# A change to a kernel

A Trainium2 kernel in raw Bass. Each change is traced through the code before it is run; then its result is given, and at the end why.

## The inputs

From the reference program:

~~~python
kernel_name = 'mk_macaron_d1_jaxref_r4_1d248c'
_drawn_inputs = setup_inputs
def setup_inputs(seed: int=0):
    np.random.seed(seed)
    _w = jnp.asarray
    def _L0_attn_setup():
        import jax, jax.numpy as jnp
        import numpy as np
        import math
        B, S, D = (4, 512, 256)
        H = 16
        HD = D // H
        DL = 64
        LAMBDA_DECAY = 0.01
        key = jax.random.key(seed)
        ks = jax.random.split(key, 8)
        sc = lambda fan_in: 1.0 / math.sqrt(fan_in)
        return {'x': jax.random.normal(ks[0], (B, S, D), dtype=jnp.float32), 'W_q': jax.random.normal(ks[1], (D, D), dtype=jnp.float32) * sc(D), 'W_k': jax.random.normal(ks[2], (D, D), dtype=jnp.float32) * sc(D), 'W_v': jax.random.normal(ks[3], (D, D), dtype=jnp.float32) * sc(D), 'W_o': jax.random.normal(ks[4], (D, D), dtype=jnp.float32) * sc(D), 'W_down_kv': jax.random.normal(ks[5], (D, DL), dtype=jnp.float32) * sc(D), 'W_up_k': jax.random.normal(ks[6], (DL, D), dtype=jnp.float32) * sc(DL), 'W_up_v': jax.random.normal(ks[7], (DL, D), dtype=jnp.float32) * sc(DL)}
    _L0_attn_in = _L0_attn_setup()
    def _L0_ffn_setup():
        import jax, jax.numpy as jnp
        import numpy as np
        EMBED = 256
        NUM_EXPERTS = 8
        TOP_K = 2
        key = jax.random.key(seed)
        ks = jax.random.split(key, 6)
        scale = EMBED ** (-0.5)
        return {'x': jax.random.normal(ks[0], (4, 1024, EMBED), jnp.float32), 'router_w': jax.random.normal(ks[1], (EMBED, NUM_EXPERTS), jnp.float32) * scale, 'router_b': jnp.zeros((NUM_EXPERTS,), jnp.float32), 'we_gate': jax.random.normal(ks[2], (NUM_EXPERTS, EMBED, EMBED), jnp.float32) * scale, 'we_up': jax.random.normal(ks[3], (NUM_EXPERTS, EMBED, EMBED), jnp.float32) * scale, 'we_down': jax.random.normal(ks[4], (NUM_EXPERTS, EMBED, EMBED), jnp.float32) * scale}
    _L0_ffn_in = _L0_ffn_setup()
    _d = {'L0_attn_x': _L0_attn_in['x'], 'L0_attn_W_q': _L0_attn_in['W_q'], 'L0_attn_W_k': _L0_attn_in['W_k'], 'L0_attn_W_v': _L0_attn_in['W_v'], 'L0_attn_W_o': _L0_attn_in['W_o'], 'L0_attn_W_down_kv': _L0_attn_in['W_down_kv'], 'L0_attn_W_up_k': _L0_attn_in['W_up_k'], 'L0_attn_W_up_v': _L0_attn_in['W_up_v'], 'L0_ffn_router_w': _L0_ffn_in['router_w'], 'L0_ffn_router_b': _L0_ffn_in['router_b'], 'L0_ffn_we_gate': _L0_ffn_in['we_gate'], 'L0_ffn_we_up': _L0_ffn_in['we_up'], 'L0_ffn_we_down': _L0_ffn_in['we_down']}
    _x0 = _d['L0_attn_x']
    _d['L0_attn_x'] = jax.random.normal(jax.random.fold_in(jax.random.key(seed), 1), (16, 1024, 256), dtype=_x0.dtype)
    del _x0
    return _d
def setup_inputs(seed=0):
    import zlib
    import numpy as np
    out = dict(_drawn_inputs(seed))
    spreads = {'L0_ffn_router_b': (0.0, 0.1)}
    factors = {}
    for name, (base, spread) in spreads.items():
        noise = np.random.default_rng([zlib.crc32(name.encode()), seed]).standard_normal(out[name].shape)
        drawn = base * np.exp(spread * noise) if base else spread * noise
        out[name] = jnp.asarray(drawn.astype(out[name].dtype))
    for name, factor in factors.items():
        out[name] = (out[name] * factor).astype(out[name].dtype)
    return out
~~~

## The kernel

This version passes the check below. Parts that the changes do not touch are left out, as marked.

~~~python
import concourse.bass as bass
from concourse import mybir
from contextlib import ExitStack
import numpy as np
F32 = mybir.dt.float32
BF16 = mybir.dt.bfloat16
F32R = mybir.dt.float32r
I32 = mybir.dt.int32
U32 = mybir.dt.uint32
ACT = mybir.ActivationFunctionType
ALU = mybir.AluOpType
AX = mybir.AxisListType
D = 256
S = 1024
H = 16
HD = 16
DL = 64
E = 8
LAM = 0.01
EPS = 1e-5
NS = 10
FAR = (float(np.exp(LAM * S / 4)), float(np.exp(-LAM * S / 4)))
NP = 12
NR = 3
class Queue:
    def __init__(self, sem):
        self.sem, self.n, self.items, self.seen, self.hold = sem, 0, [], {}, []
    def do(self, f, *after, mark=True):
        waits = []
        after, self.hold = [*self.hold, *after], []
        for tok in after:
            if tok is None:
                continue
            s, v, key = tok
            if self.seen.get(key, 0) < v:
                self.seen[key] = v
                waits.append((s, v))
        tok = None
        if mark:
            self.n += 1
            tok = (self.sem, self.n, id(self.sem))
        self.items.append((waits, f, (self.sem, 1) if mark else None))
        return tok
    def dma(self, stream, out, in_, *after):
        self.do(lambda e: e.dma_start(out, in_), *after, mark=False)
        waits, f, _ = self.items[-1]
        self.items[-1] = (waits, f, (stream.sem, 16))
        return stream.count()
    def last(self):
        return (self.sem, self.n, id(self.sem)) if self.n else None
    def run(self, eng):
        for waits, f, inc in self.items:
            for s, v in waits:
                eng.wait_ge(s, v)
            ins = f(eng)
            if inc:
                ins.then_inc(*inc)
class Stream:
    def __init__(self, sem):
        self.sem, self.n = sem, 0
    def count(self):
        self.n += 16
        return self.last()
    def last(self):
        return (self.sem, self.n, id(self.sem)) if self.n else None
class Core:
    def __init__(self, nc, ctx):
        self.nc, self.ctx, self.streams = nc, ctx, []
        self.pe, self.dve, self.act, self.pool, self.sp = (
            Queue(self.sem(n)) for n in ("s_pe", "s_dve", "s_act", "s_pool", "s_sp"))
        ps = ctx.enter_context(nc.psum_tensor("psum", [128, 4096], F32))
        self.bank = [ps[:, 512 * i:512 * i + 512] for i in range(8)]
        self.A = self.bank[0:4]
        self.T = self.bank[4:7]
        self.V = self.bank[7]
        self.a_n = 0
        self.a_free = [None] * len(self.A)
    def sem(self, name):
        return self.ctx.enter_context(self.nc.semaphore(name))
    def stream(self, name):
        self.streams.append(Stream(self.sem(name)))
        return self.streams[-1]
    def unit(self, fill, use):
        self.empty(*self.filled(fill), use)
    def filled(self, fill):
        i = self.a_n % len(self.A)
        self.a_n += 1
        return i, fill(self.A[i], self.a_free[i])
    def empty(self, i, tok, use):
        self.a_free[i] = use(self.A[i], tok)
    def meet(self):
        at = [q.last() for q in (self.pe, self.dve, self.act, self.pool, self.sp)]
        at += [s.last() for s in self.streams]
        for q in (self.pe, self.dve, self.act, self.pool, self.sp):
            q.hold = at
    def mm(self, out, lhsT, rhs, *after, start=True, stop=True, mark=True):
        return self.pe.do(lambda e: e.matmul(out, lhsT, rhs, start=start, stop=stop), *after, mark=mark)
    def tr(self, out, in_, ident, *after, mark=True):
        return self.pe.do(lambda e: e.transpose(out, in_, ident), *after, mark=mark)
CAP = 16512
CB = CAP // 128
NBLK = 264
HALVES = ((0, 0), (0, 1), (1, 0)) * 2
class Ring:
    def __init__(self, banks):
        self.banks, self.n, self.free = banks, 0, [None] * len(banks)
    def take(self):
        i = self.n % len(self.banks)
        self.n += 1
        return i, self.banks[i], self.free[i]
def moe(c, NT, xin, out, xs, ys, cst, w, begin, tag, tables=None):
    nc, pe, dve, act, pool, sp = c.nc, c.pe, c.dve, c.act, c.pool, c.sp
    ctx = ExitStack()
    def sb(name, shape, dt=F32):
        return ctx.enter_context(nc.sbuf_tensor(tag + name, shape, dt))
    wgu = [sb(f"wgu{i}", [128, 2, E * 512], F32R) for i in range(2)]
    wdn = [sb(f"wdn{i}", [128, 2, E * D], F32R) for i in range(2)]
    wst = sb("wst", [128, 2, 2, D])
    rw = sb("rw", [128, 2, E])
    rb = sb("rb", [128, E])
    ident = sb("ident", [128, 128])
    tri = sb("tri", [128, 128], BF16)
    ones = sb("ones", [128, 128], BF16)
    trif = sb("trif", [128, 128])
    misc = sb("misc", [128, 8 + 8 + 1])
    iota8, ecap, iotap = misc[:, 0:8], misc[:, 8:16], misc[:, 16:17]
    jf = sb("jf", [1, NBLK])
    zero = sb("zero", [128, D])
    P = sb("P", [128, NT, 2])
    EX = sb("EX", [128, NT, 2])
    M = sb("M", [128, NT, 2])
    XB, Z = 8, 4
    X = sb("X", [128, XB, 4, D])
# ... lines 134 to 140 left out
    m8 = sb("m8", [128, Z, 4, 8])
    i8 = sb("i8", [128, Z, 4, 8], U32)
    OH = sb("OH", [128, Z, 4, 2, E])
    O = sb("O", [128, Z, 4, E], BF16)
    base = sb("base", [128, 2, E])
    rk = sb("rk", [128, Z, 4, E])
    pr = sb("pr", [128, Z, 4, 2, E])
    idx = sb("idx", [128, XB, 4, 2], U32)
    s_w, s_pad = (c.stream(tag + n) for n in ("w", "pad"))
    s_ld = [c.stream(f"{tag}ld{i}") for i in range(XB)]
    s_sc = [c.stream(f"{tag}sc{i}") for i in range(XB)]
    def dv(f, *after):
        return dve.do(f, *after)
    ldc = None
    for dst, src in ((ident[:], cst["ident"]), (trif[:], cst["tri"]), (misc[:], cst["misc"]), (jf[:], cst["jf"]),
                     (rw[:], w["rw"].rearrange("(k p) n -> p k n", p=128)),
                     (rb[:], w["rb"].rearrange("(o n) -> o n", o=1).to_broadcast([128, E]))):
        ldc = sp.dma(s_w, dst, src, *begin)
    k1 = dv(lambda e: e.tensor_copy(tri[:], trif[:]), ldc)
    k2 = dv(lambda e: e.memset(ones[:], 1.0))
    k3 = dv(lambda e: e.memset(zero[:], 0.0))
    bt = dv(lambda e: e.tensor_copy(base[:, 0, :], ecap), ldc)
    setup = bt
    xv = xin.rearrange("(g t p) d -> g p t d", p=128, t=4)
    ov = None if tables else out.rearrange("(g t p) d -> g p t d", p=128, t=4)
    NG = NT // 4
    ring = Ring(c.bank)
    okd = {}
    scat = {}
    loads = {}
    def load(g):
        loads[g] = sp.dma(s_ld[g % XB], X[:, g % XB], xv[g], scat.get(g - XB))
    for g in range(min(XB, NG)):
        load(g)
    tb = {}
    bts = [bt]
    def route(g):
        z, xb = g % Z, g % XB
        zb = g % 2
        pz = tb.get(g - Z)
        for t in range(4):
            a = dv(lambda e, t=t, z=z, xb=xb: e.bn_stats(st[:, z, t, :], X[:, xb, t, :]), loads[g], pz)
        for t in range(4):
            a2 = dv(lambda e, t=t, z=z: e.bn_aggr(mv[:, z, t, :], st[:, z, t, :]), a)
        a = dv(lambda e, z=z: e.tensor_scalar_add(ve[:, z, :], mv[:, z, :, 1], EPS), a2)
        yield
        q = act.do(lambda e, z=z: e.activation(sq[:, z, :], ve[:, z, :], ACT.Sqrt), a, pz)
        yield
        a = dv(lambda e, z=z: e.reciprocal(rs[:, z, :], sq[:, z, :]), q)
        a = dv(lambda e, z=z: e.tensor_tensor(sq[:, z, :], rs[:, z, :], rs[:, z, :], ALU.mult), a)
        a = dv(lambda e, z=z: e.tensor_tensor(sq[:, z, :], sq[:, z, :], ve[:, z, :], ALU.mult), a)
        a = dv(lambda e, z=z: e.tensor_scalar(sq[:, z, :], sq[:, z, :], -0.5, 1.5, ALU.mult, ALU.add), a)
        a = dv(lambda e, z=z: e.tensor_tensor(rs[:, z, :], rs[:, z, :], sq[:, z, :], ALU.mult), a)
        for t in range(4):
# ... lines 195 to 210 left out
        okd[g] = tok
        yield
        a = ring.free[i] = dv(lambda e, z=z, bank=bank: e.tensor_tensor(
            lg[:, z], bank[:, 0:32].rearrange("p (t e) -> p t e", t=4),
            rb[:].rearrange("p (o e) -> p o e", o=1).to_broadcast([128, 4, E]), ALU.add), tok)
        for t in range(4):
            b1 = dv(lambda e, t=t, z=z: e.max(m8[:, z, t, :], lg[:, z, t, :]), a)
        for t in range(4):
            b2 = dv(lambda e, t=t, z=z: e.max_index(i8[:, z, t, :], m8[:, z, t, :], lg[:, z, t, :]), b1)
        dv(lambda e, z=z, g=g: e.tensor_copy(M[:, 4 * g:4 * g + 4, :], m8[:, z, :, 0:2]), b1)
        b3 = dv(lambda e, z=z, g=g: e.tensor_copy(EX[:, 4 * g:4 * g + 4, :], i8[:, z, :, 0:2]), b2)
        b4 = dv(lambda e, z=z, g=g: e.tensor_tensor(
            OH[:, z], EX[:, 4 * g:4 * g + 4, :].rearrange("p t (k o) -> p t k o", o=1).to_broadcast([128, 4, 2, E]),
            iota8.rearrange("p (a b e) -> p a b e", a=1, b=1).to_broadcast([128, 4, 2, E]), ALU.is_equal), b3)
        b5 = dv(lambda e, z=z: e.tensor_tensor(O[:, z], OH[:, z, :, 0, :], OH[:, z, :, 1, :], ALU.add), b4, tb.get(("pe", g - Z)))
        yield
        i, bank, free = ring.take()
        r4 = bank[:, 0:32].rearrange("p (t e) -> p t e", t=4)
        c.mm(r4, tri[:], O[:, z], b5, free, k1, k2, start=True, stop=False)
        for t in range(3):
            c.mm(r4[:, t + 1:4, :], ones[:], O[:, z, t:t + 1, :].to_broadcast([128, 3 - t, E]), start=False, stop=(t == 2))
        for t in range(4):
            tok = c.mm(bank[:, 32:40], ones[:], O[:, z, t, :], start=(t == 0), stop=(t == 3))
        tb[("pe", g)] = tok
        yield
        b6 = dv(lambda e, z=z, zb=zb, r4=r4: e.tensor_tensor(
            rk[:, z], r4, base[:, zb].rearrange("p (o e) -> p o e", o=1).to_broadcast([128, 4, E]), ALU.add), tok, bts[0])
        bts[0] = ring.free[i] = dv(lambda e, zb=zb, bank=bank: e.tensor_tensor(base[:, 1 - zb], base[:, zb], bank[:, 32:40], ALU.add),
                               b6)
        b7 = dv(lambda e, z=z: e.tensor_tensor(
            pr[:, z], OH[:, z], rk[:, z].rearrange("p t (o e) -> p t o e", o=1).to_broadcast([128, 4, 2, E]), ALU.mult), b6)
        b8 = dv(lambda e, z=z, g=g: e.tensor_reduce(P[:, 4 * g:4 * g + 4, :], pr[:, z], op=ALU.add, axis=AX.X), b7)
        b9 = dv(lambda e, g=g, xb=xb: e.tensor_copy(idx[:, xb], P[:, 4 * g:4 * g + 4, :]), b8, scat.get(g - XB))
        tb[g] = b9
        for t in range(4):
            for k in range(2):
                pool.do(lambda e, t=t, k=k, xb=xb: e.indirect_dma_start(
                    xs, bass.IndirectOffsetOnAxis(ap=idx[:, xb, t, k:k + 1], axis=0), X[:, xb, t, :], None),
                    b9, k3, *(begin if g == 0 else ()), mark=False)
                wts, f, _ = pool.items[-1]
                pool.items[-1] = (wts, f, (s_sc[xb].sem, 16))
                scat[g] = s_sc[xb].count()
    s_ws = [c.stream(f"{tag}ws{i}") for i in range(2)]
    wfree = [None, None]
    wl = None
    def high(i, ld, dst):
        return act.do(lambda e: e.activation(dst[0], wst[:, i], ACT.Copy), ld)
    def low(i, hi, dst):
        lo = dv(lambda e: e.tensor_tensor(dst[1], wst[:, i], dst[0].bitcast(F32), ALU.subtract), hi)
        wfree[i] = lo
        return lo
# ... lines 262 to 266 left out
    def weights():
        def fetch(i):
            return sp.dma(s_ws[i % 2], wst[:, i % 2], shares[i][0].rearrange("(k p) n -> p k n", p=128), wfree[i % 2], *begin)
        nxt = fetch(0)
        for i, (_s, dst) in enumerate(shares):
            ld, nxt = nxt, None
            if wlow:
                wlow.pop()()
            if i + 1 < len(shares):
                nxt = fetch(i + 1)
            hi = high(i % 2, ld, dst)
            wlow.append(lambda i=i, hi=hi, dst=dst: low(i % 2, hi, dst))
            yield
        wlow.pop()()
    wgen = weights()
    live = {}
    for g in range(NG + 4):
        while len(loads) < NG and len(loads) - XB in scat:
            load(len(loads))
        if g < NG:
            live[g] = route(g)
        for back, steps in ((4, 1), (2, 2), (3, 2), (1, 1), (0, 2)):
            if 0 <= g - back < NG:
                for _s in range(steps):
                    next(live[g - back], None)
        next(wgen, None)
    for _s in wgen:
        pass
    wl = dve.last()
    bt = bts[0]
    zf = NG % 2
    cnt = sb("cnt", [128, E])
    nbi = sb("nbi", [128, E], I32)
    nb = sb("nb", [128, E])
    bend = sb("bend", [128, E])
    ysh = sb("ysh", [128, E])
    dl = sb("dl", [128, E])
    tot = sb("tot", [128, 1])
    padf = sb("padf", [128, E])
    padi = sb("padi", [128, E], U32)
    jt = sb("jt", [1, 4, NBLK])
    tabE = sb("tabE", [1, NBLK], I32)
    tabR = sb("tabR", [1, NBLK], I32)
    G = sb("G", [128, NT, 2])
    T1 = sb("T1", [128, NT, 2])
    yi = sb("yi", [128, NT, 2], U32)
    a = dv(lambda e: e.tensor_scalar(padf[:], base[:, zf], iotap, None, ALU.add), bt)
    padr = dv(lambda e: e.tensor_copy(padi[:], padf[:]), a)
    for x in range(E):
        pool.do(lambda e, x=x: e.indirect_dma_start(
            xs, bass.IndirectOffsetOnAxis(ap=padi[:, x:x + 1], axis=0), zero[:], None), padr, mark=False)
        wts, f, _ = pool.items[-1]
        pool.items[-1] = (wts, f, (s_pad.sem, 16))
        pads = s_pad.count()
    scattered = [s.last() for s in s_sc] + [pads]
    a = dv(lambda e: e.tensor_tensor(cnt[:], base[:, zf], ecap, ALU.subtract), bt)
    a = dv(lambda e: e.tensor_scalar_add(cnt[:], cnt[:], 127.0), a)
    a = dv(lambda e: e.tensor_copy(nbi[:], cnt[:]), a)
    a = dv(lambda e: e.tensor_single_scalar(nbi[:], nbi[:], 7, ALU.arith_shift_right), a)
    a = dv(lambda e: e.tensor_copy(nb[:], nbi[:]), a)
    a = dv(lambda e: e.tensor_copy(bend[:, 0:1], nb[:, 0:1]), a)
    for x in range(1, E):
        a = dv(lambda e, x=x: e.tensor_tensor(bend[:, x:x + 1], bend[:, x - 1:x], nb[:, x:x + 1], ALU.add), a)
    dv(lambda e: e.tensor_scalar_add(tot[:], bend[:, E - 1:E], -1.0), a)
    a = dv(lambda e: e.tensor_tensor(ysh[:], bend[:], nb[:], ALU.subtract), a)
    a = dv(lambda e: e.tensor_scalar_mul(ysh[:], ysh[:], 128.0), a)
    a = dv(lambda e: e.tensor_tensor(ysh[:], ysh[:], ecap, ALU.subtract), a)
    a = dv(lambda e: e.tensor_scalar(dl[:], nb[:], -1.0, float(CB), ALU.mult, ALU.add), a)
    a = dv(lambda e: e.tensor_scalar(jt[:, 0], jf[:], tot[0:1, :], None, ALU.min), a)
    dv(lambda e: e.tensor_copy(jt[:, 2], jt[:, 0]), a)
    a = dv(lambda e: e.memset(jt[:, 1], 0.0))
    for x in range(E - 1):
        a = dv(lambda e, x=x: e.tensor_scalar(jt[:, 3], jt[:, 0], bend[0:1, x:x + 1], None, ALU.is_ge), a)
        dv(lambda e: e.tensor_tensor(jt[:, 1], jt[:, 1], jt[:, 3], ALU.add), a)
        a = dv(lambda e, x=x: e.scalar_tensor_tensor(jt[:, 2], jt[:, 3], dl[0:1, x:x + 1], jt[:, 2], ALU.mult, ALU.add), a)
        a = dve.last()
    dv(lambda e: e.tensor_scalar_mul(jt[:, 3], jt[:, 2], 1.0), a)
    a = dve.last()
    dv(lambda e: e.tensor_copy(tabE[:], jt[:, 1]), a)
    tabs = dv(lambda e: e.tensor_copy(tabR[:], jt[:, 3]), a)
    after = {}
    def results():
        a = tabs
        for x in range(E):
            a = dv(lambda e, x=x: e.tensor_scalar(T1[:], EX[:], float(x), ysh[:, x:x + 1], ALU.is_equal, ALU.mult), a, dve.last())
            a = dv(lambda e: e.tensor_tensor(P[:], P[:], T1[:], ALU.add), a)
        rows = dv(lambda e: e.tensor_copy(yi[:], P[:]), a)
        a = dv(lambda e: e.tensor_tensor(G[:, :, 1], M[:, :, 1], M[:, :, 0], ALU.subtract), a)
        a = act.do(lambda e: e.activation(G[:, :, 1], G[:, :, 1], ACT.Exp), a)
        a = dv(lambda e: e.tensor_scalar(T1[:, :, 0], G[:, :, 1], 2.0, 2.0, ALU.mult, ALU.add), a, rows)
        a = dv(lambda e: e.reciprocal(G[:, :, 0], T1[:, :, 0]), a)
        gates = dv(lambda e: e.tensor_tensor(G[:, :, 1], G[:, :, 1], G[:, :, 0], ALU.mult), a)
        after["rows"], after["gates"] = rows, gates
        if tables:
            sp.dma(s_w, tables[0], yi[:], rows)
            sp.dma(s_w, tables[1], G[:], gates)
    NX, NYB = 8, 6
    xb_ = X[:].rearrange("p a b d -> p (a b) d")
    xg, yb, sg, hb = xb_[:, 0:NX], xb_[:, NX:NX + NYB], xb_[:, 14:16], xb_[:, 16:18]
    xgT = sb("xgT", [128, 3, 2, 256], F32R)
    hT = sb("hT", [128, 2, 2, 256], F32R)
    s_xg = [c.stream(f"{tag}xg{i}") for i in range(NX)]
    s_yo = [c.stream(f"{tag}yo{i}") for i in range(NYB)]
    bk = c.bank
    tx = Ring([bk[0], bk[1]])
# ... lines 372 to 377 left out
    dwn = {}
    ydone = {}
    pe_regs = {}
    quiet = [tabs, act.last(), pe.last(), *scattered]
    def xload(j):
        def f(e):
            r = e.value_load(tabR[0:1, j:j + 1], min_val=0, max_val=8 * CB - 1)
            return e.dma_start(xg[:, j % NX], xs[bass.ds(r * 128, 128), :])
        sp.do(f, tabs, *quiet, n_tr.get(j - NX), mark=False)
        wts, f, _ = sp.items[-1]
        sp.items[-1] = (wts, f, (s_xg[j % NX].sem, 16))
        xl[j] = s_xg[j % NX].count()
    def trx(j):
        i, bank, free = tx.take()
        for k in range(2):
            tok = c.tr(bank[:, 128 * k:128 * k + 128], xg[:, j % NX, 128 * k:128 * k + 128], ident[:], xl[j], free, *quiet)
        n_tr[j] = tok
        hi = act.do(lambda e: e.activation(xgT[:, j % 3, 0], bank[:, 0:256], ACT.Copy), tok, gud.get(j - 3))
        tx.free[i] = xtd[j] = dv(lambda e: e.tensor_tensor(
            xgT[:, j % 3, 1], bank[:, 0:256], xgT[:, j % 3, 0].bitcast(F32), ALU.subtract), hi, gud.get(j - 3))
    def gate_up(j):
        def f(e):
            r = e.value_load(tabE[0:1, j:j + 1], min_val=0, max_val=E - 1)
            rE[j] = r
            return None
        pe.do(f, tabs, mark=False)
        i, bank, free = gu.take()
        for k, (p, q) in enumerate(HALVES):
            tok = pe.do(lambda e, k=k, p=p, q=q, bank=bank: e.matmul(
                bank, xgT[:, j % 3, p, 128 * (k // 3):128 * (k // 3) + 128], wgu[q][:, k // 3, bass.ds(rE[j] * 512, 512)],
                start=(k == 0), stop=(k == 5)), xtd[j], free, wl)
        gud[j] = tok
        a = act.do(lambda e: e.activation(sg[:, j % 2], bank[:, 0:256], ACT.Silu), tok, hd.get(j - 2), quiet[2])
        hd[j] = gu.free[i] = dv(lambda e: e.tensor_tensor(hb[:, j % 2], sg[:, j % 2], bank[:, 256:512], ALU.mult), a,
                                trh.get(j - 2))
    def trh_(j):
        i, bank, free = th.take()
        for k in range(2):
            tok = c.tr(bank[:, 128 * k:128 * k + 128], hb[:, j % 2, 128 * k:128 * k + 128], ident[:], hd[j], free)
        trh[j] = tok
        hi = dv(lambda e: e.tensor_copy(hT[:, j % 2, 0], bank[:, 0:256]), tok, dwn.get(j - 2))
        th.free[i] = htd[j] = dv(lambda e: e.tensor_tensor(
            hT[:, j % 2, 1], bank[:, 0:256], hT[:, j % 2, 0].bitcast(F32), ALU.subtract), hi)
    def down(j):
        i, bank, free = yk.take()
        for k, (p, q) in enumerate(HALVES):
            tok = pe.do(lambda e, k=k, p=p, q=q, bank=bank: e.matmul(
                bank[:, 0:D], hT[:, j % 2, p, 128 * (k // 3):128 * (k // 3) + 128], wdn[q][:, k // 3, bass.ds(rE[j] * D, D)],
                start=(k == 0), stop=(k == 5)), htd[j], free)
        dwn[j] = tok
        eng = act
        cp = lambda e: e.activation(yb[:, j % NYB], bank[:, 0:D], ACT.Copy)
        a = yk.free[i] = eng.do(cp, tok, s_yo[j % NYB].last())
        ydone[j] = sp.dma(s_yo[j % NYB], ys[128 * j:128 * j + 128, :], yb[:, j % NYB], a)
    NB = min(NBLK, 2 * NT + 8)
    for j in range(min(NX, NB)):
        xload(j)
    trx(0)
    trx(1)
    for j in range(NB + 2):
        if j < NB:
            gate_up(j)
        if j == 4:
            results()
        if 1 <= j < NB + 1:
            trh_(j - 1)
        if j + 2 < NB:
            trx(j + 2)
        if j >= 2:
            down(j - 2)
        if j + NX < NB:
            xload(j + NX)
    if tables:
        ctx.close()
        return [s.last() for s in (s_w, *s_yo)]
    yall = [s.last() for s in s_yo]
    quiet = [dve.last(), act.last(), pe.last()]
    CBF = 3
    Xc = X[:, 0:CBF]
    Y = sb("Y", [128, CBF, 8, D])
    s_cl = [c.stream(f"{tag}cl{i}") for i in range(CBF)]
    s_cg = [c.stream(f"{tag}cg{i}") for i in range(CBF)]
    s_co = [c.stream(f"{tag}co{i}") for i in range(CBF)]
    last = {}
    for g in range(NG):
        z = g % CBF
        ld = sp.dma(s_cl[z], Xc[:, z], xv[g], *quiet, *yall, s_co[z].last())
        for t in range(4):
            for k in range(2):
                pool.do(lambda e, t=t, k=k, g=g, z=z: e.indirect_dma_start(
                    Y[:, z, 2 * t + k, :], None, ys[0:128 * NB, :],
                    bass.IndirectOffsetOnAxis(ap=yi[:, 4 * g + t, k:k + 1], axis=0)), *yall, after["rows"], last.get(g - CBF), mark=False)
                wts, f, _ = pool.items[-1]
                pool.items[-1] = (wts, f, (s_cg[z].sem, 16))
                got = s_cg[z].count()
        for t in range(4):
            a = dv(lambda e, t=t, z=z, g=g: e.scalar_tensor_tensor(
                Xc[:, z, t], Y[:, z, 2 * t], G[:, 4 * g + t, 0:1], Xc[:, z, t], ALU.mult, ALU.add), ld, got, after["gates"])
        for t in range(4):
            a2 = dv(lambda e, t=t, z=z, g=g: e.scalar_tensor_tensor(
                Xc[:, z, t], Y[:, z, 2 * t + 1], G[:, 4 * g + t, 1:2], Xc[:, z, t], ALU.mult, ALU.add), a)
        last[g] = a2
        sp.dma(s_co[z], ov[g], Xc[:, z], a2)
    ctx.close()
    return [s.last() for s in s_co]
def attention(c, B, x0, ys, tables, x1, x2, parts, mdram, cst, w):
    nc, pe, dve, act, pool, sp = c.nc, c.pe, c.dve, c.act, c.pool, c.sp
    ctx = ExitStack()
    def sb(name, shape, dt=F32):
        return ctx.enter_context(nc.sbuf_tensor("at_" + name, shape, dt))
    qst = sb("qst", [99, NS, 2, S], BF16)
    kst = sb("kst", [99, NS, 2, S], BF16)
    P = sb("P", [128, NP, 512])
    NSD = 40
    Sd = sb("Sd", [128, NSD, 128])
    V = sb("V", [128, 2, 8, H, 17])
    XR = sb("XR", [128, 8, D])
# ... lines 495 to 498 left out
    OT = sb("OT", [128, 8, D])
    OF = sb("OF", [128, 2, 512])
# ... lines 501 to 533 left out
    def fold(a):
        return a.rearrange("(k p) n -> p k n", p=128)
# ... lines 536 to 547 left out
        def fill(bank, free, i=i):
            for j in range(2):
                t = c.tr(bank[:, 128 * j:128 * j + 128], wk[:, i, 128 * j:128 * j + 128], ident[:],
                         wsum, loaded, free)
            return t
        def use(bank, tok, i=i):
            fT[i] = dve.do(lambda e: e.tensor_copy(
                Ou[:, 0].rearrange("p (j i q) -> p j i q", j=2, i=2)[:, :, i, :],
                bank[:, 0:256].rearrange("p (j q) -> p j q", j=2)), tok, wsum)
            return fT[i]
        c.unit(fill, use)
    def fill_wkv(bank, free):
        for i in range(2):
            for j in range(2):
                t = c.mm(bank[:, i * DL:(i + 1) * DL], Ou[:, 0, 256 * j + 128 * i:256 * j + 128 * i + 128],
                         wd[:, j, :], fT[0], fT[1], free, start=(j == 0), stop=(j == 1))
        return t
    def use_wkv(bank, tok):
        return dve.do(lambda e: e.tensor_copy(wkv[:], bank[:, 0:128].rearrange("p (k n) -> p k n", k=2)), tok)
    c.unit(fill_wkv, use_wkv)
    setup = dve.last()
# ... lines 569 to 572 left out
    xl = {}
    def xload(b, *after):
        sp.dma(s_x, XR[:], x0[b].rearrange("(t p) d -> p t d", p=128), *after)
        sp.dma(s_x, yib[:], tables[0][:, 8 * b:8 * b + 8, :], added.get(b - 1))
        xl[b] = sp.dma(s_x, gab[:], tables[1][:, 8 * b:8 * b + 8, :], added.get(b - 1))
        return xl[b]
    added, x1s = {}, {}
    rows = xT[:].rearrange("p k (t d) -> p (k t) d", d=D)
    def combine(b):
        ld = xload(b) if b == 0 else xl[b]
        for half in range(2):
            for t in range(4):
                for k in range(2):
                    pool.do(lambda e, t=t, k=k, half=half: e.indirect_dma_start(
                        rows[:, 2 * t + k, :], None, ys,
                        bass.IndirectOffsetOnAxis(ap=yib[:, 4 * half + t, k:k + 1], axis=0)),
                        ld, prepd.get(b - 1), added.get(b), mark=False)
                    wts, f, _ = pool.items[-1]
                    pool.items[-1] = (wts, f, (s_y.sem, 16))
                    got = s_y.count()
            for _s in range(20):
                yield
            a = None
            for k in range(2):
                for t in range(4):
                    tt = 4 * half + t
                    a = dve.do(lambda e, t=t, tt=tt, k=k: e.scalar_tensor_tensor(
                        XR[:, tt, :], rows[:, 2 * t + k, :], gab[:, tt, k:k + 1], XR[:, tt, :], ALU.mult, ALU.add),
                        got, ld, dve.last() if k and not t else None)
                    if t == 3:
                        yield
            added[b] = a
        x1s[b] = sp.dma(s_x1, x1[b].rearrange("(t p) d -> p t d", p=128), XR[:], added[b])
        for _s in range(3):
            yield
# ... lines 608 to 616 left out
        a2 = act.do(lambda e: e.activation(sq[:], ve[:], ACT.Sqrt), a)
# ... lines 618 to 633 left out
                def fill(bank, free, ch=ch, k=k):
                    for t in range(4):
                        tok = c.tr(bank[:, 128 * t:128 * t + 128], XR[:, 4 * ch + t, 128 * k:128 * k + 128],
                                   ident[:], xn, free)
                    return tok
                def use(bank, tok, ch=ch, k=k):
                    xTd[ch] = act.do(lambda e: e.activation(xT[:, k, 512 * ch:512 * ch + 512], bank[:], ACT.Copy),
                                     tok, added[b], prepd.get(b - 1))
                    return xTd[ch]
# ... lines 643 to 647 left out
            def fill(bank, free, ch=ch):
                for k in range(2):
                    tok = c.mm(bank[0:DL, :], wkv[:, k, :], xT[:, k, 512 * ch:512 * ch + 512], xTd[ch], setup, free,
                               start=(k == 0), stop=(k == 1))
                return tok
            def use(bank, tok, ch=ch):
                latd[ch] = act.do(lambda e: e.activation(lat[:, 512 * ch:512 * ch + 512], bank[0:DL, :], ACT.Copy), tok)
                return latd[ch]
# ... lines 656 to 669 left out
                    def use(bank, tok):
                        prev = st_pool.get("q")
                        for v in range(2):
                            st_pool["f"] = act.do(lambda e, v=v, far=far: e.activation(
                                qf[:, v], bank[:], ACT.Copy, scale=far[v]), tok, prev)
                        return st_pool["f"]
# ... lines 676 to 700 left out
            def fill(bank, free):
                for j in range(2):
                    t = 2 * t2 + j
                    tok = c.mm(bank[:, 256 * j:256 * j + 256], lat[:, 128 * t:128 * t + 128], wuv[:], latd[t // 4], free)
                return tok
            def use(bank, tok):
                vdone[b] = act.do(lambda e, t2=t2, b=b: e.activation(
                    V[:, b % 2, 2 * t2:2 * t2 + 2, :, 0:16],
                    bank[:].rearrange("p (t h d) -> p t h d", t=2, h=H), ACT.Copy), tok, vread.get(b - 2))
                return vdone[b]
# ... lines 711 to 718 left out
    NH = B * H
# ... lines 720 to 797 left out
        def turn():
            def fill(bank, free):
                mt = c.tr(bank[0:8, 0:128], m[:, z, :], ident[:], mdone[n], free)
                mreadpe[n] = mt
                return mt
            def use(bank, tok):
                t0[0] = dve.do(lambda e: e.tensor_scalar_mul(mT[:, y], bank[0:8, 0:128], -1.0), tok)
                return t0[0]
            c.unit(fill, use)
        def split():
            t1 = dve.do(lambda e: e.tensor_copy(mp[:, y, 0, :], mT[:, y]), t0[0], wrote.get(n - 2))
            t2 = dve.do(lambda e: e.tensor_tensor(mT[:, y], mT[:, y], mp[:, y, 0, :], ALU.subtract), t1)
            t3 = dve.do(lambda e: e.tensor_copy(mp[:, y, 1, :], mT[:, y]), t2)
            t0[1] = dve.do(lambda e: e.tensor_tensor(mp[:, y, 2, :], mT[:, y], mp[:, y, 1, :], ALU.subtract), t3)
        def send():
            wrote[n] = sp.dma(s_m[y], mdram[z], mp[:, y], t0[1], mrow.get(n - 4))
            for v in range(2):
                mrow[n] = sp.dma(s_mr[s], qst[96:99, s, v, :].rearrange("c (t q) -> c t q", q=128),
                                 mdram[z].rearrange("t c q -> c t q"), wrote[n], free_of(n))
        return [turn, split, send]
    def free_of(n):
        return tdone[(n - NS) // 4] if n >= NS else None
# ... lines 820 to 875 left out
    def normed(g, qh, ev):
        b = g // 4
        def fill(bank, free):
            for t in range(4):
                tok = c.tr(bank[:, 128 * t:128 * t + 128], Ou[:, qh, 128 * t:128 * t + 128], ident[:], ev, free)
            wfold[("o", qh)] = tok
            oread.add((g + 1, qh))
            return tok
# ... lines 884 to 897 left out
        resl = {}
        def resload(tt):
            r = tt % NR
            resl[tt] = sp.dma(s_res[r], res[:, r, :], x1[b, 128 * tt:128 * tt + 128, :], x1s[b], s_yr[r].last())
        for tt in range(NR):
# ... lines 903 to 905 left out
                def fill(bank, free):
                    for t in range(4):
                        tok = c.tr(bank[:, 128 * t:128 * t + 128], OT[:, 4 * ch + t, 128 * k:128 * k + 128],
                                   ident[:], otd, free)
                    wfold["otr"] = tok
                    return tok
                def use(bank, tok):
                    wfold["of"] = act.do(lambda e, k=k: e.activation(OF[:, k, :], bank[:], ACT.Copy), tok, wfold.get("pj"))
                    return wfold["of"]
# ... lines 915 to 920 left out
                def fill(bank, free):
                    for k in range(2):
                        tok = c.mm(bank[:, 0:D], OF[:, k, 128 * t:128 * t + 128], wo[:, k, :], wfold["of"], free,
                                   start=(k == 0), stop=(k == 1))
                    wfold["pj"] = tok
                    return tok
                def use(bank, tok):
                    rr = dve.do(lambda e, r=r: e.tensor_tensor(res[:, r, :], bank[:, 0:D], res[:, r, :], ALU.add), tok, ld)
                    sp.dma(s_yr[r], x2[b, 128 * tt:128 * tt + 128, :], res[:, r, :], rr)
                    return rr
# ... lines 931 to 937 left out
        for _ in work:
# ... lines 939 to 946 left out
    LEAD = 8
    ahead = [(f(b), 64 * (4 * b - back) + at) for b in range(1, B) for f, back, at in ((combine, 6, 0), (prep, 5, -8))]
    def advance():
        if next(ahead[0][0], 1) == 1:
            ahead.pop(0)
    while sdone[0] < min(2 * (32 + LEAD), 16 * NH):
        next(ss)
        if ahead:
            advance()
    step = 0
    for g in t_stream():
        if step % 64 in (4, 16, 28, 44) and g and nf < NH:
            while nf // H not in pdone:
                advance()
            fill_stack(nf)
            nf += 1
        due = len(ahead) and step >= ahead[0][1]
        next(ss, None)
        if due and step % 8 not in (1, 3, 5):
            advance()
        elif late_work and (step % 4 == 1 or not due) and next(late_work[0], 1) == 1:
            late_work.pop(0)
        step += 1
    for _ in ss:
        pass
    for w_ in late_work:
        for _ in w_:
            pass
    ctx.close()
    return [s.last() for s in s_yr]
def consts():
    t = np.arange(S, dtype=np.float64) - (S / 4 - 0.5)
    i = np.arange(128, dtype=np.float64)
    e = np.arange(E, dtype=np.float32)
    misc = np.concatenate([np.tile(e, (128, 1)), np.tile(e * CAP, (128, 1)), i[:, None]], 1).astype(np.float32)
    return {
        "tri": (i[:, None] < i[None, :]).astype(np.float32),
        "misc": misc,
        "jf": np.arange(NBLK, dtype=np.float32)[None, :],
        "ident": np.eye(128, dtype=np.float32),
        "decn": np.tile(np.exp(-LAM * t[:512]).astype(np.float32), (128, 1)),
        "decp": np.tile(np.exp(LAM * t[:512]).astype(np.float32), (128, 1)),
        "dm": np.exp(np.minimum(0.0, 2 * LAM * (i[:, None] - i[None, :]))).astype(np.float32),
    }
_INS = ['L0_attn_x', 'L0_attn_W_q', 'L0_attn_W_k', 'L0_attn_W_v', 'L0_attn_W_o', 'L0_attn_W_down_kv', 'L0_attn_W_up_k',
        'L0_attn_W_up_v', 'L0_ffn_router_w', 'L0_ffn_router_b', 'L0_ffn_we_gate', 'L0_ffn_we_up', 'L0_ffn_we_down']
_ROUTE = ("ident", "tri", "misc", "jf")
def program(nc, a, cst, out):
    B = 16
    x, wq, wk, wv, wo, wdn, wuk, wuv, rw, rb, eg, eu, ed = a
    with ExitStack() as ctx:
        c = Core(nc, ctx)
        x1 = nc.dram_tensor("x1", [B, S, D], F32).ap()
        x2 = nc.dram_tensor("x2", [B, S, D], F32).ap()
        xs = nc.dram_tensor("xs", [E * CAP, D], F32).ap()
        ys = nc.dram_tensor("ys", [NBLK * 128, D], F32).ap()
        parts = nc.dram_tensor("parts", [2, 2, H, 3, HD, 2, S], BF16).ap()
        mdram = nc.dram_tensor("mdram", [4, 8, 3, 128], BF16).ap()
        tables = [nc.dram_tensor(f"table{i}", [128, B * S // 128, 2], dt).ap() for i, dt in enumerate((U32, F32))]
        we = {"rw": rw, "rb": rb, "g": eg, "u": eu, "d": ed}
        wa = {"q": wq, "k": wk, "v": wv, "o": wo, "down": wdn, "upk": wuk, "upv": wuv}
        def flat(t):
            return t.rearrange("b s d -> (b s) d")
        moe(c, B * S // 128, flat(x), None, xs, ys, cst, we, [], "m1", tables)
        c.meet()
        attention(c, B, x, ys, tables, x1, x2, parts, mdram, cst, wa)
        c.meet()
        moe(c, B * S // 128, flat(x2), flat(out), xs, ys, cst, we, [], "m2")
        ends = [s.last() for s in c.streams if s.n]
        block = ctx.enter_context(nc.Block())
        @block.sync
        def _(e):
            c.sp.run(e)
            for sem, n, _k in ends:
                e.wait_ge(sem, n)
        @block.scalar
        def _(e):
            c.act.run(e)
        @block.vector
        def _(e):
            c.dve.run(e)
        @block.tensor
        def _(e):
            c.pe.run(e)
        @block.gpsimd
        def _(e):
            c.pool.run(e)
def kernel(**inputs):
    import concourse.bacc as _bacc
    from concourse.bass_utils import run_bass_kernel_spmd as _run
    nc = _bacc.Bacc("TRN2", target_bir_lowering=False, num_devices=1)
    arrays, args = {}, []
    for name in _INS:
        v = np.ascontiguousarray(inputs[name])
        arrays[f"in_{name}"] = v
        args.append(nc.dram_tensor(f"in_{name}", v.shape, mybir.dt.from_np(v.dtype), kind="ExternalInput").ap())
    cst = {}
    for name, v in consts().items():
        arrays[f"const_{name}"] = v
        cst[name] = nc.dram_tensor(f"const_{name}", v.shape, F32, kind="ExternalInput").ap()
    out = nc.dram_tensor("out", (16, S, D), F32, kind="ExternalOutput").ap()
# ... lines 1048 to 1051 left out
~~~

## The check

Each version is built for the chip and then run in the instruction-level simulator with its race detector on. The run must end, and the outputs must be finite and agree with the reference within bounds. A version can fail by a data race, a semaphore race, a deadlock, NaN or inf, wrong values, a read of memory that it has not written, or a refusal by the build. The simulator fills memory that was never written with NaN and refuses most reads of bytes that still belong to an earlier tile.

## Change 1, to the kernel above

~~~diff
--- before.py
+++ after.py
@@ -97,9 +97,8 @@
         return self.pe.do(lambda e: e.matmul(out, lhsT, rhs, start=start, stop=stop), *after, mark=mark)
     def tr(self, out, in_, ident, *after, mark=True):
         return self.pe.do(lambda e: e.transpose(out, in_, ident), *after, mark=mark)
-CAP = 16512
-CB = CAP // 128
-NBLK = 264
+NBLK = 272
+XROWS = 16 * (8192 + 128)
 HALVES = ((0, 0), (0, 1), (1, 0)) * 2
 class Ring:
     def __init__(self, banks):
@@ -108,9 +107,12 @@
         i = self.n % len(self.banks)
         self.n += 1
         return i, self.banks[i], self.free[i]
-def moe(c, NT, xin, out, xs, ys, cst, w, begin, tag, tables=None):
+def moe(c, NT, xin, out, xs, ys, cst, w, begin, tag, tables=None, H=1):
     nc, pe, dve, act, pool, sp = c.nc, c.pe, c.dve, c.act, c.pool, c.sp
     ctx = ExitStack()
+    CB = NT // H + 1
+    CAP = 128 * CB
+    NR_ = H * E
     def sb(name, shape, dt=F32):
         return ctx.enter_context(nc.sbuf_tensor(tag + name, shape, dt))
     wgu = [sb(f"wgu{i}", [128, 2, E * 512], F32R) for i in range(2)]
@@ -122,8 +124,10 @@
     tri = sb("tri", [128, 128], BF16)
     ones = sb("ones", [128, 128], BF16)
     trif = sb("trif", [128, 128])
-    misc = sb("misc", [128, 8 + 8 + 1])
-    iota8, ecap, iotap = misc[:, 0:8], misc[:, 8:16], misc[:, 16:17]
+    misc = sb("misc", [128, 17])
+    iota8, region, iotap = misc[:, 0:8], misc[:, 0:NR_], misc[:, 16:17]
+    first = sb("first", [128, NR_])
+    fin = sb("fin", [128, NR_])
     jf = sb("jf", [1, NBLK])
     zero = sb("zero", [128, D])
     P = sb("P", [128, NT, 2])
@@ -159,8 +163,8 @@
     k1 = dv(lambda e: e.tensor_copy(tri[:], trif[:]), ldc)
     k2 = dv(lambda e: e.memset(ones[:], 1.0))
     k3 = dv(lambda e: e.memset(zero[:], 0.0))
-    bt = dv(lambda e: e.tensor_copy(base[:, 0, :], ecap), ldc)
-    setup = bt
+    fs = dv(lambda e: e.tensor_scalar_mul(first[:], region, float(CAP)), ldc)
+    bt = dv(lambda e: e.tensor_copy(base[:, 0, :], first[:, 0:E]), fs)
     xv = xin.rearrange("(g t p) d -> g p t d", p=128, t=4)
     ov = None if tables else out.rearrange("(g t p) d -> g p t d", p=128, t=4)
     NG = NT // 4
@@ -237,6 +241,11 @@
             rk[:, z], r4, base[:, zb].rearrange("p (o e) -> p o e", o=1).to_broadcast([128, 4, E]), ALU.add), tok, bts[0])
         bts[0] = ring.free[i] = dv(lambda e, zb=zb, bank=bank: e.tensor_tensor(base[:, 1 - zb], base[:, zb], bank[:, 32:40], ALU.add),
                                b6)
+        if (g + 1) % (NG // H) == 0:
+            part = (g + 1) // (NG // H)
+            bts[0] = dv(lambda e: e.tensor_copy(fin[:, E * part - E:E * part], base[:, 1 - zb]), bts[0])
+            if part < H:
+                bts[0] = dv(lambda e: e.tensor_copy(base[:, 1 - zb], first[:, E * part:E * part + E]), bts[0])
         b7 = dv(lambda e, z=z: e.tensor_tensor(
             pr[:, z], OH[:, z], rk[:, z].rearrange("p t (o e) -> p t o e", o=1).to_broadcast([128, 4, 2, E]), ALU.mult), b6)
         b8 = dv(lambda e, z=z, g=g: e.tensor_reduce(P[:, 4 * g:4 * g + 4, :], pr[:, z], op=ALU.add, axis=AX.X), b7)
@@ -289,55 +298,59 @@
             if 0 <= g - back < NG:
                 for _s in range(steps):
                     next(live[g - back], None)
-        next(wgen, None)
+        if g >= 5:
+            next(wgen, None)
     for _s in wgen:
         pass
     wl = dve.last()
     bt = bts[0]
-    zf = NG % 2
-    cnt = sb("cnt", [128, E])
-    nbi = sb("nbi", [128, E], I32)
-    nb = sb("nb", [128, E])
-    bend = sb("bend", [128, E])
-    ysh = sb("ysh", [128, E])
-    dl = sb("dl", [128, E])
+    cnt = sb("cnt", [128, NR_])
+    nbi = sb("nbi", [128, NR_], I32)
+    nb = sb("nb", [128, NR_])
+    bend = sb("bend", [128, NR_])
+    ysh = sb("ysh", [128, NR_])
+    dl = sb("dl", [128, NR_])
     tot = sb("tot", [128, 1])
-    padf = sb("padf", [128, E])
-    padi = sb("padi", [128, E], U32)
+    padf = sb("padf", [128, NR_])
+    padi = sb("padi", [128, NR_], U32)
     jt = sb("jt", [1, 4, NBLK])
     tabE = sb("tabE", [1, NBLK], I32)
     tabR = sb("tabR", [1, NBLK], I32)
     G = sb("G", [128, NT, 2])
     T1 = sb("T1", [128, NT, 2])
     yi = sb("yi", [128, NT, 2], U32)
-    a = dv(lambda e: e.tensor_scalar(padf[:], base[:, zf], iotap, None, ALU.add), bt)
+    a = dv(lambda e: e.tensor_scalar(padf[:], fin[:], iotap, None, ALU.add), bt)
     padr = dv(lambda e: e.tensor_copy(padi[:], padf[:]), a)
-    for x in range(E):
-        pool.do(lambda e, x=x: e.indirect_dma_start(
-            xs, bass.IndirectOffsetOnAxis(ap=padi[:, x:x + 1], axis=0), zero[:], None), padr, mark=False)
-        wts, f, _ = pool.items[-1]
-        pool.items[-1] = (wts, f, (s_pad.sem, 16))
+    for x in range(NR_):
+        def pad(e, x=x):
+            r = e.value_load(padi[0:1, x:x + 1], min_val=0, max_val=NR_ * CAP - 128)
+            return e.dma_start(xs[bass.ds(r, 128), :], zero[:])
+        sp.do(pad, padr, k3, mark=False)
+        wts, f, _ = sp.items[-1]
+        sp.items[-1] = (wts, f, (s_pad.sem, 16))
         pads = s_pad.count()
     scattered = [s.last() for s in s_sc] + [pads]
-    a = dv(lambda e: e.tensor_tensor(cnt[:], base[:, zf], ecap, ALU.subtract), bt)
+    a = dv(lambda e: e.tensor_tensor(cnt[:], fin[:], first[:], ALU.subtract), bt)
     a = dv(lambda e: e.tensor_scalar_add(cnt[:], cnt[:], 127.0), a)
     a = dv(lambda e: e.tensor_copy(nbi[:], cnt[:]), a)
     a = dv(lambda e: e.tensor_single_scalar(nbi[:], nbi[:], 7, ALU.arith_shift_right), a)
     a = dv(lambda e: e.tensor_copy(nb[:], nbi[:]), a)
     a = dv(lambda e: e.tensor_copy(bend[:, 0:1], nb[:, 0:1]), a)
-    for x in range(1, E):
+    for x in range(1, NR_):
         a = dv(lambda e, x=x: e.tensor_tensor(bend[:, x:x + 1], bend[:, x - 1:x], nb[:, x:x + 1], ALU.add), a)
-    dv(lambda e: e.tensor_scalar_add(tot[:], bend[:, E - 1:E], -1.0), a)
+    dv(lambda e: e.tensor_scalar_add(tot[:], bend[:, NR_ - 1:NR_], -1.0), a)
     a = dv(lambda e: e.tensor_tensor(ysh[:], bend[:], nb[:], ALU.subtract), a)
     a = dv(lambda e: e.tensor_scalar_mul(ysh[:], ysh[:], 128.0), a)
-    a = dv(lambda e: e.tensor_tensor(ysh[:], ysh[:], ecap, ALU.subtract), a)
+    a = dv(lambda e: e.tensor_tensor(ysh[:], ysh[:], first[:], ALU.subtract), a)
     a = dv(lambda e: e.tensor_scalar(dl[:], nb[:], -1.0, float(CB), ALU.mult, ALU.add), a)
     a = dv(lambda e: e.tensor_scalar(jt[:, 0], jf[:], tot[0:1, :], None, ALU.min), a)
     dv(lambda e: e.tensor_copy(jt[:, 2], jt[:, 0]), a)
     a = dv(lambda e: e.memset(jt[:, 1], 0.0))
-    for x in range(E - 1):
+    for x in range(NR_ - 1):
         a = dv(lambda e, x=x: e.tensor_scalar(jt[:, 3], jt[:, 0], bend[0:1, x:x + 1], None, ALU.is_ge), a)
         dv(lambda e: e.tensor_tensor(jt[:, 1], jt[:, 1], jt[:, 3], ALU.add), a)
+        if x % E == E - 1:
+            dv(lambda e: e.scalar_tensor_tensor(jt[:, 1], jt[:, 3], -float(E), jt[:, 1], ALU.mult, ALU.add), dve.last())
         a = dv(lambda e, x=x: e.scalar_tensor_tensor(jt[:, 2], jt[:, 3], dl[0:1, x:x + 1], jt[:, 2], ALU.mult, ALU.add), a)
         a = dve.last()
     dv(lambda e: e.tensor_scalar_mul(jt[:, 3], jt[:, 2], 1.0), a)
@@ -348,7 +361,11 @@
     def results():
         a = tabs
         for x in range(E):
-            a = dv(lambda e, x=x: e.tensor_scalar(T1[:], EX[:], float(x), ysh[:, x:x + 1], ALU.is_equal, ALU.mult), a, dve.last())
+            for p in range(H):
+                tt = slice(p * NT // H, (p + 1) * NT // H)
+                last_ = dv(lambda e, x=x, tt=tt, r=E * p + x: e.tensor_scalar(
+                    T1[:, tt], EX[:, tt], float(x), ysh[:, r:r + 1], ALU.is_equal, ALU.mult), a, dve.last())
+            a = last_
             a = dv(lambda e: e.tensor_tensor(P[:], P[:], T1[:], ALU.add), a)
         rows = dv(lambda e: e.tensor_copy(yi[:], P[:]), a)
         a = dv(lambda e: e.tensor_tensor(G[:, :, 1], M[:, :, 1], M[:, :, 0], ALU.subtract), a)
@@ -381,7 +398,7 @@
     quiet = [tabs, act.last(), pe.last(), *scattered]
     def xload(j):
         def f(e):
-            r = e.value_load(tabR[0:1, j:j + 1], min_val=0, max_val=8 * CB - 1)
+            r = e.value_load(tabR[0:1, j:j + 1], min_val=0, max_val=NR_ * CB - 1)
             return e.dma_start(xg[:, j % NX], xs[bass.ds(r * 128, 128), :])
         sp.do(f, tabs, *quiet, n_tr.get(j - NX), mark=False)
         wts, f, _ = sp.items[-1]
@@ -429,7 +446,53 @@
         cp = lambda e: e.activation(yb[:, j % NYB], bank[:, 0:D], ACT.Copy)
         a = yk.free[i] = eng.do(cp, tok, s_yo[j % NYB].last())
         ydone[j] = sp.dma(s_yo[j % NYB], ys[128 * j:128 * j + 128, :], yb[:, j % NYB], a)
-    NB = min(NBLK, 2 * NT + 8)
+    NB = 2 * NT + NR_
+    CBF = 3
+    if not tables:
+        Xc = xb_[:, 20:32].rearrange("p (a b) d -> p a b d", b=4)
+        Y = sb("Y", [128, CBF, 8, D])
+        s_cl = [c.stream(f"{tag}cl{i}") for i in range(CBF)]
+        s_cg = [c.stream(f"{tag}cg{i}") for i in range(CBF)]
+        s_co = [c.stream(f"{tag}co{i}") for i in range(CBF)]
+    added = {}
+    def fetch(g, *after_):
+        z = g % CBF
+        ld = sp.dma(s_cl[z], Xc[:, z], xv[g], *quiet, s_co[z].last())
+        for t in range(4):
+            for k in range(2):
+                pool.do(lambda e, t=t, k=k, g=g, z=z: e.indirect_dma_start(
+                    Y[:, z, 2 * t + k, :], None, ys[0:128 * NB, :],
+                    bass.IndirectOffsetOnAxis(ap=yi[:, 4 * g + t, k:k + 1], axis=0)), *after_, after["rows"],
+                    added.get(g - CBF), mark=False)
+                wts, f, _ = pool.items[-1]
+                pool.items[-1] = (wts, f, (s_cg[z].sem, 16))
+        return ld, s_cg[z].count()
+    def add(g, ld, got):
+        z = g % CBF
+        for t in range(4):
+            a = dv(lambda e, t=t, z=z, g=g: e.scalar_tensor_tensor(
+                Xc[:, z, t], Y[:, z, 2 * t], G[:, 4 * g + t, 0:1], Xc[:, z, t], ALU.mult, ALU.add), ld, got, after["gates"])
+        for t in range(4):
+            a2 = dv(lambda e, t=t, z=z, g=g: e.scalar_tensor_tensor(
+                Xc[:, z, t], Y[:, z, 2 * t + 1], G[:, 4 * g + t, 1:2], Xc[:, z, t], ALU.mult, ALU.add), a)
+        added[g] = a2
+    def combine(groups, *after_):
+        got = {}
+        for g in [*groups, None, None]:
+            if g is not None:
+                got[g] = fetch(g, *after_)
+            yield
+            n = len(got)
+            if g is not None and g - 1 in got:
+                add(g - 1, *got[g - 1])
+            if g is None and groups[-1] not in added:
+                add(groups[-1], *got[groups[-1]])
+            for q in groups:
+                if q in added and q not in stored and (q + 1 in added or g is None):
+                    stored.add(q)
+                    sp.dma(s_co[q % CBF], ov[q], Xc[:, q % CBF], added[q])
+    stored = set()
+    early = iter(())
     for j in range(min(NX, NB)):
         xload(j)
     trx(0)
@@ -447,37 +510,18 @@
             down(j - 2)
         if j + NX < NB:
             xload(j + NX)
+        if H > 1 and j == NB // H + 4:
+            early = combine(range(NG // H), *[s.last() for s in s_yo])
+        if j % 7 == 0:
+            next(early, None)
     if tables:
         ctx.close()
         return [s.last() for s in (s_w, *s_yo)]
+    for _s in early:
+        pass
     yall = [s.last() for s in s_yo]
-    quiet = [dve.last(), act.last(), pe.last()]
-    CBF = 3
-    Xc = X[:, 0:CBF]
-    Y = sb("Y", [128, CBF, 8, D])
-    s_cl = [c.stream(f"{tag}cl{i}") for i in range(CBF)]
-    s_cg = [c.stream(f"{tag}cg{i}") for i in range(CBF)]
-    s_co = [c.stream(f"{tag}co{i}") for i in range(CBF)]
-    last = {}
-    for g in range(NG):
-        z = g % CBF
-        ld = sp.dma(s_cl[z], Xc[:, z], xv[g], *quiet, *yall, s_co[z].last())
-        for t in range(4):
-            for k in range(2):
-                pool.do(lambda e, t=t, k=k, g=g, z=z: e.indirect_dma_start(
-                    Y[:, z, 2 * t + k, :], None, ys[0:128 * NB, :],
-                    bass.IndirectOffsetOnAxis(ap=yi[:, 4 * g + t, k:k + 1], axis=0)), *yall, after["rows"], last.get(g - CBF), mark=False)
-                wts, f, _ = pool.items[-1]
-                pool.items[-1] = (wts, f, (s_cg[z].sem, 16))
-                got = s_cg[z].count()
-        for t in range(4):
-            a = dv(lambda e, t=t, z=z, g=g: e.scalar_tensor_tensor(
-                Xc[:, z, t], Y[:, z, 2 * t], G[:, 4 * g + t, 0:1], Xc[:, z, t], ALU.mult, ALU.add), ld, got, after["gates"])
-        for t in range(4):
-            a2 = dv(lambda e, t=t, z=z, g=g: e.scalar_tensor_tensor(
-                Xc[:, z, t], Y[:, z, 2 * t + 1], G[:, 4 * g + t, 1:2], Xc[:, z, t], ALU.mult, ALU.add), a)
-        last[g] = a2
-        sp.dma(s_co[z], ov[g], Xc[:, z], a2)
+    for _s in combine(range(NG - NG // H, NG), *yall):
+        pass
     ctx.close()
     return [s.last() for s in s_co]
 def attention(c, B, x0, ys, tables, x1, x2, parts, mdram, cst, w):
@@ -977,11 +1021,9 @@
 def consts():
     t = np.arange(S, dtype=np.float64) - (S / 4 - 0.5)
     i = np.arange(128, dtype=np.float64)
-    e = np.arange(E, dtype=np.float32)
-    misc = np.concatenate([np.tile(e, (128, 1)), np.tile(e * CAP, (128, 1)), i[:, None]], 1).astype(np.float32)
     return {
         "tri": (i[:, None] < i[None, :]).astype(np.float32),
-        "misc": misc,
+        "misc": np.concatenate([np.tile(np.arange(16), (128, 1)), i[:, None]], 1).astype(np.float32),
         "jf": np.arange(NBLK, dtype=np.float32)[None, :],
         "ident": np.eye(128, dtype=np.float32),
         "decn": np.tile(np.exp(-LAM * t[:512]).astype(np.float32), (128, 1)),
@@ -998,7 +1040,7 @@
         c = Core(nc, ctx)
         x1 = nc.dram_tensor("x1", [B, S, D], F32).ap()
         x2 = nc.dram_tensor("x2", [B, S, D], F32).ap()
-        xs = nc.dram_tensor("xs", [E * CAP, D], F32).ap()
+        xs = nc.dram_tensor("xs", [XROWS, D], F32).ap()
         ys = nc.dram_tensor("ys", [NBLK * 128, D], F32).ap()
         parts = nc.dram_tensor("parts", [2, 2, H, 3, HD, 2, S], BF16).ap()
         mdram = nc.dram_tensor("mdram", [4, 8, 3, 128], BF16).ap()
@@ -1011,7 +1053,7 @@
         c.meet()
         attention(c, B, x, ys, tables, x1, x2, parts, mdram, cst, wa)
         c.meet()
-        moe(c, B * S // 128, flat(x2), flat(out), xs, ys, cst, we, [], "m2")
+        moe(c, B * S // 128, flat(x2), flat(out), xs, ys, cst, we, [], "m2", H=2)
         ends = [s.last() for s in c.streams if s.n]
         block = ctx.enter_context(nc.Block())
         @block.sync
~~~

### Trace

1. The hunks, in order.
   - `NBLK` goes from 264 to 272. `XROWS` = 133120 is new, and `CAP`/`CB` become locals of `moe`, with `H` and `NR_ = H * E`.
   - `misc` now holds 0..15 plus the partition index. New tiles `first` and `fin` appear.
   - `first = region * CAP`, `base[:, 0]` is seeded from it, and `setup` is gone.
   - `route` gains copies into `fin` and a reset of `base` at part ends.
   - `next(wgen)` starts at g = 5.
   - The count tiles widen to `NR_`. Pads move from eight indirect DMAs on pool to `NR_` register-addressed DMAs on sp.
   - The table arithmetic runs over `NR_` regions, with a wrap of the expert number.
   - `results` uses two slices of `T1`/`EX`.
   - `xload` has a new bound and `NB = 2 * NT + NR_`.
   - `fetch`/`add`/`combine` replace the final loop, with `Xc` on slots 20:32 of X. Half 0 is combined from j = NB//H + 4.
   - `consts`, `xs` and the second call (`H=2`) follow.

2. Sizes. For m1, NT = 128 and H = 1 give CB = 129, CAP = 16512 and NR_ = 8, so 132096 rows of `xs` are used. For m2, CB = 65, CAP = 8320 and NR_ = 16 use 133120 rows, exactly `XROWS`. A half has 64·128 = 8192 tokens, and an expert takes a token at most once. A region therefore ends at or below first + 8192, and its pad ends at or below first + 8320. The parameter `H` hides the global 16 only inside `moe`; `program` still builds `parts` with 16.

3. Start values. `fs` waits `ldc`, the last count of `s_w`, which covers all six loads. `bt` waits `fs`. `misc` has 16 + 1 columns and is cast to float32, so `iota8` is 0..7. The largest start, 15·8320 = 124800, is exact in fp32. No printed `moe` line names `setup`, `ecap` or `zf` after the change. Parts of `route` are left out.

4. Part ends in `route`. In m2, NG//H = 16. At g = 15, zb = 1: the add writes `base[:, 0]`, the copy to `fin[:, 0:8]` waits for it, and the reset of `base[:, 0]` from `first[:, 8:16]` waits for the copy. At g = 16, zb = 0 and `b6` waits `bts[0]`, now the reset. Do the new lambdas bind late on `part` and `zb`? They do, but each g has its own generator frame and both names are set once there, so the values stay right. At g = 31, zb = 1, `fin[:, 8:16]` is written and `part < H` is false. In m1 only g = 31 acts, filling `fin[:, 0:8]`. `bt = bts[0]` is then the final `fin` copy in both calls, so all of `fin` is complete for its readers.

5. Weight loop. The loop runs to g = 35; later starts only shift the work, and `for _s in wgen` drains the rest. `wl = dve.last()` is still taken afterwards.

6. Pads. `value_load(padi[0:1, x:x + 1])` runs after the wait on `padr`. On partition 0 `iotap` is 0, so r = fin[x]. The largest r in m2 is 124800 + 8192 = 132992, which equals `NR_ * CAP - 128`; in m1 it is 115584 + 16384 = 131968, also equal. The zero tile is covered by `k3`. All pads share `s_pad` and only the total is waited for, through `scattered`, matching the Trainium skill's account that only the full increment shows that data has landed.
   Can pads race with scatters still in flight? Nothing orders them. The rows are distinct: scatters write below fin[x], pads write from fin[x] up to at most the next start. The earlier form also left pads and scatters on separate semaphores with no wait. The pads remain register-addressed writes beside indirect writes, so this rests on the detector using real addresses.

7. Tables. `nb` is at most 64 per region in m2, and the sum of ceilings is at most 256 + 16 = 272 = `NB` = `NBLK`. For a block of region 8, indicators x = 0..7 are all 1, so jt[:,1] reaches 8 and the wrap subtracts 8, giving 0. Region 15 gives 15 − 8 = 7. The wrap waits `dve.last()`, the add before it. The next `is_ge` waits for the last DVE instruction, so jt[:,3] is not overwritten early. In m1 x stops at 6, so no wrap is issued. jt[:,2] adds CB − nb[x] for each passed region and stays below 16·65 = 1040, which the new bound of `xload` allows.

8. `results`. For x = 0 in m2 the slices are 0:64 with ysh column 0 and 64:128 with column 8. The second waits on the first through `dve.last()`, and the add to `P` waits on the second. Rows are exact integers below 2^24. The ranges match `fin`'s halves: groups 0..15 are tiles 0..63.

9. Space. The widened small tiles, `first`, `fin` and eight more table columns add roughly 600 bytes to a partition. `Y` existed before on the same context. The total cannot be formed, since lines 134 to 140 are left out.

10. Slot aliasing. `xg` is 0:8, `yb` 8:14, `sg` 14:16, `hb` 16:18 and `Xc` 20:32, which is 3·4 rows. Earlier users of 20:32 are route groups in X slots 5 to 7. `fetch` waits `*quiet`, which holds `tabs`, `act.last()`, `pe.last()` and every scatter. Those cover the statistics reads, transposes and scatter sources. The removed second `quiet` protected an `Xc` that overlapped `xg` and `yb`; the new one does not overlap them.

11. Early combine. NB//H = 136 and the start is j = 140. At that point `down(138)` has been recorded, so the `s_yo` tokens cover blocks 0..138. Half 0 has at most 128 + 8 = 136 blocks, so its rows lie in blocks 0..135, all written before the first gather. 140 % 7 = 0, so the first `next(early)` is taken at once. Calls come at 140, 147, ..., 273: twenty for eighteen yields.
    Is the gather from `ys[0:128 * NB, :]` a race with block writes from 139 on? The pattern spans those rows and no wait orders them. The indices in `yi` name only rows below 136·128, so no byte is shared. A detector charging the whole source pattern would object; unordered scatters over all of `xs` in the passing version speak for real addresses on the write side, though they do not prove it for reads.

12. Combine slots. Trip g: fetch(g), yield, add(g−1), store g−2. At fetch(3), slot 0, group 0's store was recorded in the tail of trip 2, so `s_co[0].last()` is that store, and `added.get(0)` protects `Y`. Middle: fetch(10) waits for group 7. End: trip 15 adds 14 and stores 13; the first None adds 15 and stores 14 and 15. The second half starts with `got` empty; fetch(16) in slot 1 waits for group 13's store and add. Group 31 is closed by the None trips.

13. Waits in a cycle or met twice? Every token names an item recorded earlier, and queues run in recorded order, so no cycle forms. The next DMA on an `s_yo` stream follows an act copy that waited for the prior one. `s_cg[z]` is refilled only after `added`, which consumed its full count.

14. m1 writes 264 blocks of a 272-block `ys`, and attention gathers from whole `ys`. Its indices are rows from at most 264 blocks, so the eight unwritten blocks are never selected.

15. Weighing. No fault is found. The riskiest access is the early gather beside later `ys` writes; `*[s.last() for s in s_yo]` at j = 140, with 136 ≤ 138, closes the true overlap. What remains is how the detector bounds indirect reads and register-addressed pads, and the unseen part of the space total. The forecast is a pass.

Verdict before the run: it passes the check (chance of passing: 75 in 100).

### Result

The version failed with a semaphore race.

~~~text
SemaphoreRace: DVE (I-55455) waits for semaphore $210 m2cg0 >= 16, which can be met by Pool (I-128531) (incremented it to 16) and also by Pool (I-128552) (incremented it to 128): on hardware the wait may pass after either.
~~~

## Trying a fix

The message says that DVE's wait for `m2cg0` at 16 can be met by one Pool gather, which brings the semaphore to 16, or by a later one, which brings it to 128. In `fetch`, the loops over four `t` and two `k` issue eight gathers, each with increment 16, so 8 * 16 = 128. Change 1 moved `count()` out of those loops into `return ld, s_cg[z].count()`, so the stream advances by 16 only, and `add(0)` reads `Y` after a wait for 16. The repair must count every gather, so that the token is 128 for the first use of a slot and 128 more for each further one. Counting beside the increment also mends `s_cg1`, `s_cg2` and the final waits in `ends`. The other printed multi-DMA loops count each DMA.

~~~diff
--- before.py
+++ after.py
@@ -467,5 +467,6 @@
                 wts, f, _ = pool.items[-1]
                 pool.items[-1] = (wts, f, (s_cg[z].sem, 16))
-        return ld, s_cg[z].count()
+                got = s_cg[z].count()
+        return ld, got
     def add(g, ld, got):
         z = g % CBF
~~~

Each `add` now waits for all eight gathers of its group, and the slot's next gathers follow that `add` through `added`, so no later increment can meet the wait early. No tile or semaphore is added. The larger counts create no cycle, since the awaited gathers depend only on earlier work. A fault hidden so far may show: early gathers beside later `ys` writes, or pads beside scatters, if the detector charges whole ranges. A pass is likelier. Chance of passing: 82 in 100.

The patched version passed the check.

The run confirms the count: with one `count()` per gather, the check passes, though the patched version was not run on a chip. The patch cures the fault, since the wait now needs every gather of its group, and it gives up no overlap that was safe. The two risks in the forecast, early gathers beside later `ys` writes and pads beside scatters, were not refused in this run.

## Why change 1 failed

For a wait for at least a count, an increment that the wait does not count, and that is large enough to stand in for a counted one, is safe only when it is ordered after the wait or after the increments that are counted. The other seven gathers of a group are ordered after neither, and the message names one of them. The removed loop counted all eight with `got = s_cg[z].count()` inside the `k` loop. A chip would be harmed: the Trainium skill's DMA page says that only the full increment shows that the data has landed, so the vector engine could read `Y` before most of the rows arrive.

The trace in hindsight. Step 13 is where it went wrong: "`s_cg[z]` is refilled only after `added`, which consumed its full count". The full count was assumed, and the single `count()` was never set against the eight increments above it, though the diff showed the removed loop beside the new helper.

Step 12 followed slots, stores and `added` tokens without any semaphore value. Its claim that `added.get(0)` protects `Y` holds only for the reads of that add: an add released early can leave gathers of group 0 still writing the slot beside those of group 3. Slot 0 is visited 11 times, which would end at a token of 176 against a real count of 1408. Step 15's "No fault is found", and its list of what remains, which names only the detector's bounds and the space total, fall with step 13.

Step 11 left open whether the early gather from `ys[0:128 * NB, :]` would be charged with the whole slice. The patched version keeps that slice and passed, so this check did not refuse it. The same run let attention gather from the whole of `ys`, as step 14 expected, and accepted the pads that step 6 was unsure of.

To carry over. When a loop of DMAs is moved into a helper, multiply the increments recorded per call and compare the product with the value the returned token waits for. A `count()` that leaves the inner loop changes the wait even though every DMA stays the same.
